# A change to a kernel

A Trainium2 kernel in raw Bass. Each change is traced through the code before it is run; then its result is given, and at the end why.

## The inputs

From the reference program:

~~~python
kernel_name = 'mk_cond_resid_d2_seqx_r8_c2f0b0'
_drawn_inputs = setup_inputs
def setup_inputs(seed: int=0):
    np.random.seed(seed)
    _w = jnp.asarray
    def _rec_inputs():
        import jax
        import jax.numpy as jnp
        _rk = jax.random.key(seed)
        x = -0.000125 + 0.9999 * jax.random.normal(jax.random.fold_in(_rk, 1), (32, 128, 128), jnp.float32)
        _lenS = 128 - jax.random.randint(jax.random.fold_in(_rk, 7), (32,), 0, max(1, 128 // 4) + 1, jnp.int32)
        _lenS2 = 128 - jax.random.randint(jax.random.fold_in(_rk, 8), (32,), 0, max(1, 128 // 4) + 1, jnp.int32)
        cond_1024 = -0.00493535 + 1.00056 * jax.random.normal(jax.random.fold_in(_rk, 11), (32, 128), jnp.float32)
        return (x, cond_1024)
    x, cond_1024 = _rec_inputs()
    def _L0_cond_setup():
        import jax, jax.numpy as jnp
        import numpy as np
        import math
        N, T, D, H = (64, 64, 128, 128)
        key = jax.random.key(seed)
        k1, k2, k3, k4 = jax.random.split(key, 4)
        x = jax.random.normal(k1, (N, T, D), dtype=jnp.float32)
        h0 = jax.random.normal(k2, (N, H), dtype=jnp.float32)
        Wx = jax.random.normal(k3, (D, 4 * H), dtype=jnp.float32) / math.sqrt(D)
        Wh = jax.random.normal(k4, (H, 4 * H), dtype=jnp.float32) / math.sqrt(H)
        b = jnp.zeros((4 * H,), dtype=jnp.float32)
        return {'x': x, 'h0': h0, 'Wx': Wx, 'Wh': Wh, 'b': b}
    _L0_cond_all = _L0_cond_setup()
    _L0_cond_in = {k: v for k, v in _L0_cond_all.items() if k in ('Wx', 'Wh', 'b')}
    del _L0_cond_all
    def _L1_cond_setup():
        import jax, jax.numpy as jnp
        from jax import lax
        import numpy as np
        B, T, U = (64, 64, 128)
        key = jax.random.key(seed)
        k1, k2, k3 = jax.random.split(key, 3)
        x = jax.random.normal(k1, (B, T, U), dtype=jnp.float32)
        h0 = jax.random.normal(k2, (B, U), dtype=jnp.float32)
        limit = float(np.sqrt(6.0 / (2 * U + 2 * U)))
        weight = jax.random.uniform(k3, (2 * U, 2 * U), minval=-limit, maxval=limit, dtype=jnp.float32)
        bias = jnp.zeros((2 * U,), dtype=jnp.float32)
        return {'x': x, 'h0': h0, 'weight': weight, 'bias': bias}
    _L1_cond_all = _L1_cond_setup()
    _L1_cond_in = {k: v for k, v in _L1_cond_all.items() if k in ('weight', 'bias')}
    del _L1_cond_all
    return {'x': x, 'cond_1024': cond_1024, 'L0_cond_Wx': _L0_cond_in['Wx'], 'L0_cond_Wh': _L0_cond_in['Wh'], 'L0_cond_b': _L0_cond_in['b'], 'L1_cond_weight': _L1_cond_in['weight'], 'L1_cond_bias': _L1_cond_in['bias']}
def setup_inputs(seed=0):
    import zlib
    import numpy as np
    out = dict(_drawn_inputs(seed))
    spreads = {'L0_cond_b': (0.0, 0.1), 'L1_cond_bias': (0.0, 0.1)}
    factors = {}
    for name, (base, spread) in spreads.items():
        noise = np.random.default_rng([zlib.crc32(name.encode()), seed]).standard_normal(out[name].shape)
        drawn = base * np.exp(spread * noise) if base else spread * noise
        out[name] = jnp.asarray(drawn.astype(out[name].dtype))
    for name, factor in factors.items():
        out[name] = (out[name] * factor).astype(out[name].dtype)
    return out
~~~

## The kernel

This version passes the check below. Lines that stand in the diff are not repeated here, as marked.

~~~python
import concourse.bass as bass
from concourse import mybir
from contextlib import ExitStack
F32 = mybir.dt.float32
BF16 = mybir.dt.bfloat16
ALU = mybir.AluOpType
ACT = mybir.ActivationFunctionType
P = 128
N = 32
T = 128
# ... lines 11 to 20 stand in the diff
    ctx = ExitStack()
    with ctx:
        def sb(name, shape, dt=F32):
            return ctx.enter_context(nc.sbuf_tensor(name, shape, dt))
        def bank(name):
            return ctx.enter_context(nc.psum_tensor(name, [P, 512], F32))
        def sem(name):
            return ctx.enter_context(nc.semaphore(name))
        x_rows = sb("x_rows", [P, 2, P])
        cond_rows = sb("cond_rows", [N, P])
        wx_raw = sb("wx_raw", [P, NG * P])
        wh_raw = sb("wh_raw", [P, NG * P])
        w1_raw = sb("w1_raw", [P, 2, 2 * P])
# ... lines 34 to 51 stand in the diff
        hT = sb("hT", [P, BODY, N])
        h_rest = sb("h_rest", [P, 2, N])
# ... lines 54 to 59 stand in the diff
        pair1 = sb("pair1", [P, 2, N])
        u_rest = sb("u_rest", [P, 2, N])
        u_low = sb("u_low", [P, 2, N], BF16)
        out_rows = sb("out_rows", [P, 2, P])
# ... lines 64 to 78 stand in the diff
        ifg_ready, o_ready = sem("ifg_ready"), sem("o_ready")
        pair_ready, cell_ready, tanh_c_ready = sem("pair_ready"), sem("cell_ready"), sem("tanh_c_ready")
        h_ready = sem("h_ready")
        a1_summed, acts1_ready = sem("a1_summed"), sem("acts1_ready")
# ... lines 83 to 89 stand in the diff
        def upper(ap):
            return ap.bitcast(BF16).rearrange("p (n two) -> p n two", two=2)[:, :, 1]
        def u_of(j):
            return acts1[:, (j + 1) % BODY, 2, :]
        def a0_group(c):
            return a0[c][:, 0:GS * 3 * N].rearrange("p (t g n) -> p t g n", t=GS, g=3)
        def ao_group(c):
            return ao[c][:, 0:GS * N].rearrange("p (t n) -> p t n", t=GS)
        def a0_step(j):
            o = (j % GS) * 3 * N
            return a0[j // GS % 2][:, o:o + 3 * N]
        def ao_step(j):
            o = (j % GS) * N
            return ao[j // GS % 2][:, o:o + N]
        def a1_step(j):
            o = (j % GS) * 2 * N
            return a1[j // GS % 2][:, o:o + 2 * N]
        def schedule(eng, body):
            body(0, True, False)
            with eng.Fori(BODY, T - BODY, BODY) as s0:
                body(s0, False, False)
# ... lines 111 to 136 stand in the diff
                g0 = s0 // GS if isinstance(s0, int) else s0 // GS
                for c in range(2):
                    s = s0 + c * GS
                    if not (last):
                        sp.wait_ge(x_turned, s + 2 * GS)
                        load_x(g0 + c + 3, (c + 1) % 2) if not (last) else None
                    if not first:
                        sp.wait_ge(out_ready, s - GS)
                        store_out(g0 + c - 2, c)
            body(0, True, False)
            with sp.Fori(BODY, T - 2 * BODY, BODY) as s0:
                body(s0, False, False)
            for s in range(T - 2 * BODY, T, GS):
                g = s // GS
                if g + 3 < GROUPS:
                    sp.wait_ge(x_turned, s + 2 * GS)
                    load_x(g + 3, (g + 1) % 2)
                sp.wait_ge(out_ready, s - GS)
                store_out(g - 2, g % 2)
            for g in range(GROUPS, GROUPS + 2):
# ... lines 157 to 167 stand in the diff
                                 start=True, stop=False, skip_group_check=True)
                nc.tensor.matmul(ao_group(c), bias_lhs[:, :],
# ... lines 170 to 176 stand in the diff
                                 bias_lhs[:, :],
                                 pick[:, NG:NG + 2].unsqueeze(1).unsqueeze(3).to_broadcast([P, GS, 2, N]),
                                 start=True, stop=False, skip_group_check=True)
            def project1(c, q):
# ... lines 181 to 215 stand in the diff
                project1(c, 0)
                project1(c, 1)
# ... lines 218 to 224 stand in the diff
            pe.wait_ge(wx_ready, 1)
# ... lines 226 to 232 stand in the diff
                    other = (c + 1) % 2
# ... lines 234 to 296 stand in the diff
                act.wait_ge(a1_summed, r + 1)
                nc.scalar.activation(acts1[:, b, 0:4:3, :], a1_step(j).rearrange("p (g n) -> p g n", g=2),
# ... lines 299 to 316 stand in the diff
                    layer0(s, j)
                    if not (first and c == 0):
# ... lines 319 to 326 stand in the diff
                layer0(s, j)
# ... lines 328 to 342 stand in the diff
            def then(ins):
# ... lines 344 to 366 stand in the diff
                nc.vector.tensor_tensor(h_rest[:, j % 2, :], hT[:, j % BODY, :], upper(hT[:, j % BODY, :]),
                                        ALU.subtract).then_inc(h_rest_ready, 1)
                dve.wait_ge(h_rest_ready, s + 2)
                nc.vector.tensor_tensor(h_low[:, j % 2, :], h_rest[:, j % 2, :], upper(h_rest[:, j % 2, :]),
                                        ALU.subtract).then_inc(h_low_ready, 1)
            def layer1(r, j):
                b = j % BODY
                dve.wait_ge(acts1_ready, r + 1)
                nc.vector.scalar_tensor_tensor(out=pair1[:, :, :], in0=acts1[:, b, 0:2, :], scalar=1.0,
                                               in1=acts1[:, b, 2:4, :], op0=ALU.add,
                                               op1=ALU.mult).then_inc(pair1_ready, 1)
                dve.wait_ge(pair1_ready, r + 1)
                nc.vector.scalar_tensor_tensor(out=u_of(j), in0=pair1[:, 0, :], scalar=0.5,
                                               in1=pair1[:, 1, :], op0=ALU.mult,
                                               op1=ALU.add).then_inc(u_ready, 1)
                split_u_high(r, j)
            def split_u_high(r, j):
                dve.wait_ge(u_ready, r + 2)
                nc.vector.tensor_tensor(u_rest[:, j % 2, :], u_of(j), upper(u_of(j)),
                                        ALU.subtract).then_inc(u_rest_ready, 1)
            def split_u_low(r, j):
                dve.wait_ge(u_rest_ready, r + 2)
                nc.vector.tensor_tensor(u_low[:, j % 2, :], u_rest[:, j % 2, :], upper(u_rest[:, j % 2, :]),
                                        ALU.subtract).then_inc(u_low_ready, 1)
            def add_layer0(c, t0, t1):
                return nc.vector.scalar_tensor_tensor(
                    out=x1T[:, c, t0:t1, :].rearrange("p t n -> p (t n)"),
                    in0=hT[:, c * GS + t0:c * GS + t1, :].rearrange("p t n -> p (t n)"), scalar=0.5,
                    in1=xT[:, c, t0:t1, :].rearrange("p t n -> p (t n)"), op0=ALU.mult, op1=ALU.add)
            def add_layer1(c, count):
                dve.wait_ge(u_ready, count + 1)
                runs = [(0, GS)] if c == 0 else [(0, GS - 1), (GS - 1, GS)]
                for t0, t1 in runs:
                    j = c * GS + t0 + 1
                    ins = nc.vector.scalar_tensor_tensor(
# ... lines 402 to 490 stand in the diff
            add_layer1(1, T)
_INS = ["x", "cond_1024", "L0_cond_Wx", "L0_cond_Wh", "L0_cond_b", "L1_cond_weight", "L1_cond_bias"]
def kernel(**inputs):
    import numpy as _np
    import concourse.bacc as _bacc
    from concourse import mybir as _mybir
    from concourse.bass_utils import run_bass_kernel_spmd as _run
    nc = _bacc.Bacc("TRN2", target_bir_lowering=False, num_devices=1)
    arrays, args = {}, []
    for name in _INS:
        a = _np.ascontiguousarray(inputs[name])
        arrays[f"in_{name}_dram"] = a
        args.append(nc.dram_tensor(f"in_{name}_dram", a.shape, _mybir.dt.from_np(a.dtype), kind="ExternalInput").ap())
    shape = inputs["x"].shape
    out = nc.dram_tensor("out_0_dram", shape, F32, kind="ExternalOutput").ap()
    two_layer_recurrence(nc, *args, out)
    r = _run(nc, [arrays], core_ids=[0])
    return r.results[0]["out_0_dram"]
~~~

## The check

Each version is built for the chip and then run in the instruction-level simulator with its race detector on. The run must end, and the outputs must be finite and agree with the reference within bounds. A version can fail by a data race, a semaphore race, a deadlock, NaN or inf, wrong values, a read of memory that it has not written, or a refusal by the build. The simulator fills memory that was never written with NaN and refuses most reads of bytes that still belong to an earlier tile. The race detector takes semaphore waits and drains, with what follows from them, as order. Queue order serves between TensorE's matmuls and transposes, except in the row-tile case below; on another engine it does not order a compute instruction's write after an earlier compute instruction's read, whatever the distance. It also counts as data races, when nothing orders them, two engines on one PSUM bank and 32-partition quadrant, reads included; two matmuls from different row tiles of one tiling mode into one bank and quadrant; and two Pool instructions in which different Q7 cores both read or both write the same 16 partitions, the cores being counted from each operand's start partition. A wait on an engine's compute instruction covers its earlier compute instructions. Most reads of SBUF or PSUM bytes last written under another tensor's name are refused, padding included.

## Change 1, to the kernel above

~~~diff
--- before.py
+++ after.py
@@ -11,10 +11,14 @@
 GS = 4
 GROUPS = T // GS
 BODY = 2 * GS
+QUADRANT = 32
+SPLIT_STAGES = 4
+ONE_ROW = 2 * QUADRANT + 6
 LAG = GS
-GATES = ("o", "i", "f", "g")
-SOURCE = {"i": 0, "f": 1, "o": 2, "g": 3}
-NG = len(GATES)
+GATE_I, GATE_F, GATE_O, GATE_G = range(4)
+NG = 4
+IFG = (GATE_I, GATE_F, GATE_G)
+SIGMOIDS = 3
 def two_layer_recurrence(nc, x, h_first, wx, wh, b0, w1, b1, out):
     x_g = x.rearrange("n (g t) d -> g t n d", t=GS)
     out_g = out.rearrange("n (g t) d -> g t n d", t=GS)
@@ -34,18 +38,14 @@
         bias_rows = sb("bias_rows", [P, P])
         wx_s = sb("wx_s", [P, NG, P])
         w1x_s = sb("w1x_s", [P, 2, P])
-        wh_s = sb("wh_s", [P, NG * P])
-        wh_rest = sb("wh_rest", [P, 2, NG * P])
+        wh_rest = sb("wh_rest", [P, NG * P])
         wh_part = sb("wh_part", [P, 3, NG * P], BF16)
-        w1h_s = sb("w1h_s", [P, 2 * P])
-        w1h_rest = sb("w1h_rest", [P, 2, 2 * P])
+        w1h_rest = sb("w1h_rest", [P, 2 * P])
         w1h_part = sb("w1h_part", [P, 3, 2 * P], BF16)
-        rest_mid = sb("rest_mid", [P, P])
-        rest_low = sb("rest_low", [P, P])
-        part = sb("part", [P, 3, P], BF16)
+        bias_rest = sb("bias_rest", [P, P])
         bias_lhs = sb("bias_lhs", [P, P], BF16)
-        pick_sum = sb("pick_sum", [P, 6])
-        pick = sb("pick", [P, 6], BF16)
+        pick_sum = sb("pick_sum", [P, NG + 2])
+        pick = sb("pick", [P, NG + 2], BF16)
         ident = sb("ident", [P, P])
         xT = sb("xT", [P, 2, GS, N])
         x1T = sb("x1T", [P, 2, GS, N])
@@ -54,6 +54,7 @@
         h_low = sb("h_low", [P, 2, N], BF16)
         sumT = sb("sumT", [P, GS, N])
         acts = sb("acts", [P, 2, (NG + 1) * N])
+        acts_blank = sb("acts_blank", [P, 1])
         pair = sb("pair", [P, 2 * N])
         tanh_c = sb("tanh_c", [P, 2, N])
         acts1 = sb("acts1", [P, BODY, 4, N])
@@ -64,15 +65,17 @@
         a0 = [bank(f"a0_{i}") for i in range(2)]
         ao = [bank(f"ao_{i}") for i in range(2)]
         a1 = [bank(f"a1_{i}") for i in range(2)]
-        xT_ps = bank("xT_ps")
-        out_ps = bank("out_ps")
+        turned_ps = bank("turned_ps")
+        xT_ps, out_ps = turned_ps[:, 0:P], turned_ps[:, P:2 * P]
+        cell_ps = bank("cell_ps")
         x_in = [sem(f"x_in{i}") for i in range(2)]
         cond_in = sem("cond_in")
         wx_in, wh_in, w1_in, b_in = sem("wx_in"), sem("wh_in"), sem("w1_in"), sem("b_in")
         out_stored = [sem(f"out_stored{i}") for i in range(2)]
         ident_zero, ident_ready = sem("ident_zero"), sem("ident_ready")
         rows_zero = sem("rows_zero")
-        wx_ready, wh_ready, w1_ready = sem("wx_ready"), sem("wh_ready"), sem("w1_ready")
+        wx_ready = sem("wx_ready")
+        weights_split = sem("weights_split")
         bias_step, bias_ready = sem("bias_step"), sem("bias_ready")
         cond_turned = sem("cond_turned")
         ifg_summed, o_summed = sem("ifg_summed"), sem("o_summed")
@@ -83,7 +86,7 @@
         h_rest_ready, h_low_ready = sem("h_rest_ready"), sem("h_low_ready")
         pair1_ready = sem("pair1_ready")
         u_ready, u_rest_ready, u_low_ready = sem("u_ready"), sem("u_rest_ready"), sem("u_low_ready")
-        split_step = sem("split_step")
+        blank_ready = sem("blank_ready")
         x_turned, xT_ready, x1_ready = sem("x_turned"), sem("xT_ready"), sem("x1_ready")
         sum_ready, out_turned, out_ready = sem("sum_ready"), sem("out_turned"), sem("out_ready")
         block = ctx.enter_context(nc.Block())
@@ -111,26 +114,30 @@
             body(T - BODY, False, True)
         @block.gpsimd
         def _(pool):
+            nc.gpsimd.memset(ident[:, :], 0.0).then_inc(ident_zero, 1)
             nc.gpsimd.memset(bias_rows[:, :], 0.0).then_inc(ident_zero, 1)
-            nc.gpsimd.memset(ident[:, :], 0.0).then_inc(ident_zero, 1)
             pool.wait_ge(ident_zero, 2)
+            nc.gpsimd.affine_select(out=bias_rows[:, :], in_=bias_rows[:, :], compare_op=ALU.not_equal,
+                                    fill=1.0, base=-ONE_ROW, pattern=[[0, P]],
+                                    channel_multiplier=1).then_inc(rows_zero, 1)
             nc.gpsimd.affine_select(out=ident[:, :], in_=ident[:, :], compare_op=ALU.not_equal, fill=1.0,
                                     base=0, pattern=[[-1, P]], channel_multiplier=1).then_inc(ident_ready, 1)
-            nc.gpsimd.affine_select(out=bias_rows[:, :], in_=bias_rows[:, :], compare_op=ALU.not_equal,
-                                    fill=1.0, base=-6, pattern=[[0, P]],
-                                    channel_multiplier=1).then_inc(rows_zero, 1)
+            pool.wait_ge(rows_zero, 1)
+            for q in range(3):
+                r = QUADRANT * q
+                pool.dma_start(bias_rows[r:r + NG, :], b0.rearrange("(g n) -> g n", n=P)).then_inc(b_in, 16)
+                pool.dma_start(bias_rows[r + NG:r + NG + 2, :],
+                               b1.rearrange("(g n) -> g n", n=P)).then_inc(b_in, 16)
         @block.sync
         def _(sp):
             def load_x(g, slot):
-                for t in range(GS):
-                    sp.dma_start(x_rows[t * N:(t + 1) * N, slot, :], x_g[g, t]).then_inc(x_in[slot], 16)
+                sp.dma_start(x_rows[:, slot, :], x_g[g]).then_inc(x_in[slot], 16)
             def store_out(g, slot):
-                for t in range(GS):
-                    sp.dma_start(out_g[g, t], out_rows[t * N:(t + 1) * N, slot, :]).then_inc(out_stored[slot], 16)
+                sp.dma_start(out_g[g], out_rows[:, slot, :]).then_inc(out_stored[slot], 16)
             load_x(0, 0)
             sp.dma_start(wx_raw[:, :], wx).then_inc(wx_in, 16)
+            load_x(1, 1)
             sp.dma_start(w1_raw[:, :, :], w1.rearrange("(h k) n -> k h n", h=2)).then_inc(w1_in, 16)
-            load_x(1, 1)
             sp.wait_ge(x_turned, GS)
             load_x(2, 0)
             def body(s0, first, last):
@@ -157,11 +164,11 @@
                 sp.wait_ge(out_ready, GS * (g - 1))
                 store_out(g - 2, g % 2)
             for c in range(2):
-                sp.wait_ge(out_stored[c], 16 * GS * GROUPS // 2)
+                sp.wait_ge(out_stored[c], 16 * GROUPS // 2)
         @block.tensor
         def _(pe):
             def turn_x(slot):
-                nc.tensor.transpose(xT_ps[:, 0:P], x_rows[:, slot, :], ident[:, :]).then_inc(x_turned, GS)
+                nc.tensor.transpose(xT_ps, x_rows[:, slot, :], ident[:, :]).then_inc(x_turned, GS)
             def bias0(c):
                 nc.tensor.matmul(a0_group(c), bias_lhs[:, :],
                                  pick[:, 1:NG].unsqueeze(1).unsqueeze(3).to_broadcast([P, GS, 3, N]),
@@ -170,7 +177,7 @@
                                  pick[:, 0:1].unsqueeze(1).to_broadcast([P, GS, N]),
                                  start=True, stop=False, skip_group_check=True)
             def project0(c, q):
-                nc.tensor.matmul(a0_group(c)[:, :, q - 1, :] if q else ao_group(c),
+                nc.tensor.matmul(ao_group(c) if q == GATE_O else a0_group(c)[:, :, IFG.index(q), :],
                                  wx_s[:, q, :], xT[:, c, :, :], start=False, stop=False, skip_group_check=True)
             def bias1(c):
                 nc.tensor.matmul(a1[c][:, 0:GS * 2 * N].rearrange("p (t g n) -> p t g n", t=GS, g=2),
@@ -181,35 +188,38 @@
                 nc.tensor.matmul(a1[c][:, 0:GS * 2 * N].rearrange("p (t g n) -> p t g n", t=GS, g=2)[:, :, q, :],
                                  w1x_s[:, q, :], x1T[:, c, :, :], start=False, stop=False,
                                  skip_group_check=True)
-            PRODUCTS = ((0, (0, 1, 2)), (1, (0, 1)), (2, (0,)))
+            PRODUCTS = ((0, 1, 2), (0, 1), (0,))
             def layer0(s, j):
                 prev = (j - 1) % BODY
                 moving = (upper(hT[:, prev, :]), upper(h_rest[:, prev % 2, :]), h_low[:, prev % 2, :])
-                came = (h_ready, h_rest_ready, h_low_ready)
-                for m, weights in PRODUCTS:
-                    pe.wait_ge(came[m], s + 1)
-                    for q in (1, 2, 3, 0):
-                        for w in weights:
-                            mm = nc.tensor.matmul(a0_step(j)[:, (q - 1) * N:q * N] if q else ao_step(j),
-                                                  wh_part[:, w, q * P:(q + 1) * P], moving[m],
-                                                  start=False, stop=(m == 2), skip_group_check=True)
-                        if m == 2 and q == 3:
-                            mm.then_inc(ifg_summed, 1)
-                mm.then_inc(o_summed, 1)
-            def layer1(r, j, between=()):
+                def products(part, gates):
+                    for q in gates:
+                        o = IFG.index(q) * N if q != GATE_O else 0
+                        to = ao_step(j) if q == GATE_O else a0_step(j)[:, o:o + N]
+                        for w in PRODUCTS[part]:
+                            mm = nc.tensor.matmul(to, wh_part[:, w, q * P:(q + 1) * P], moving[part],
+                                                  start=False, stop=(part == 2), skip_group_check=True)
+                    return mm
+                pe.wait_ge(h_ready, s + 1)
+                products(0, IFG)
+                pe.wait_ge(h_rest_ready, s + 1)
+                products(1, IFG)
+                products(0, (GATE_O,))
+                pe.wait_ge(h_low_ready, s + 1)
+                products(2, IFG).then_inc(ifg_summed, 1)
+                products(1, (GATE_O,))
+                products(2, (GATE_O,)).then_inc(o_summed, 1)
+            def layer1(part, r, j):
                 prev = (j - 1) % BODY
-                moving = (upper(u_of(prev)), upper(u_rest[:, prev % 2, :]), u_low[:, prev % 2, :])
-                came = (u_ready, u_rest_ready, u_low_ready)
-                for m, weights in PRODUCTS:
-                    for work in between[m:m + 1]:
-                        work()
-                    pe.wait_ge(came[m], r + 1)
-                    for q in range(2):
-                        for w in weights:
-                            mm = nc.tensor.matmul(a1_step(j)[:, q * N:(q + 1) * N],
-                                                  w1h_part[:, w, q * P:(q + 1) * P], moving[m],
-                                                  start=False, stop=(m == 2), skip_group_check=True)
-                mm.then_inc(a1_summed, 1)
+                moving = (upper(u_of(prev)), upper(u_rest[:, prev % 2, :]), u_low[:, prev % 2, :])[part]
+                pe.wait_ge((u_ready, u_rest_ready, u_low_ready)[part], r + 1)
+                for q in range(2):
+                    for w in PRODUCTS[part]:
+                        mm = nc.tensor.matmul(a1_step(j)[:, q * N:(q + 1) * N],
+                                              w1h_part[:, w, q * P:(q + 1) * P], moving,
+                                              start=False, stop=(part == 2), skip_group_check=True)
+                if part == 2:
+                    mm.then_inc(a1_summed, 1)
             def start_layer1_group(r, c):
                 pe.wait_ge(x1_ready, r + GS)
                 bias1(c)
@@ -218,7 +228,7 @@
             pe.wait_ge(ident_ready, 1)
             pe.wait_ge(cond_in, 16)
             nc.tensor.transpose(out_ps[:, 0:N], cond_rows[:, :], ident[0:N, 0:N]).then_inc(cond_turned, 1)
-            pe.wait_ge(x_in[0], 16 * GS)
+            pe.wait_ge(x_in[0], 16)
             turn_x(0)
             pe.wait_ge(bias_ready, 1)
             bias0(0)
@@ -226,7 +236,7 @@
             pe.wait_ge(xT_ready, GS)
             for q in range(NG):
                 project0(0, q)
-            pe.wait_ge(wh_ready, 1)
+            pe.wait_ge(weights_split, SPLIT_STAGES)
             def body(s0, first, last):
                 for j in range(BODY):
                     s, c, k = s0 + j, j // GS, j % GS
@@ -234,63 +244,65 @@
                     more = not (last and c == 1)
                     layer0(s, j)
                     if k == 0 and more:
-                        pe.wait_ge(x_in[other], 16 * GS // BODY * (s0 + (1 if c else 0) * BODY + BODY) if c else
-                                   16 * GS // BODY * (s0 + BODY))
+                        pe.wait_ge(x_in[other], 16 // BODY * (s0 + (1 if c else 0) * BODY + BODY) if c else
+                                   16 // BODY * (s0 + BODY))
                         turn_x(other)
                     if k == 0 and not (first and c == 0):
                         if first:
-                            pe.wait_ge(w1_ready, 1)
+                            pe.wait_ge(weights_split, 2 * SPLIT_STAGES)
                         start_layer1_group(s - LAG, other)
-                    work = []
+                    r, l = s - LAG, (j - LAG) % BODY
+                    two = not (first and c == 0)
                     if k == 1 and more:
-                        def open_next():
-                            bias0(other)
-                        def project_next(s=s, other=other):
-                            pe.wait_ge(xT_ready, s - 1 + 2 * GS)
-                            project0(other, 1)
-                        work = [open_next, project_next]
+                        bias0(other)
                     if k == 2 and more:
-                        work = [lambda: project0(other, 2)]
+                        project0(other, GATE_F)
                     if k == 3 and more:
-                        work = [lambda: project0(other, 3), lambda: project0(other, 0)]
-                    if first and c == 0:
-                        for w in work:
-                            w()
-                    else:
-                        layer1(s - LAG, (j - LAG) % BODY, work)
-                    if k == 2 and not first:
-                        pe.wait_ge(sum_ready, s - 2 - GS)
-                        nc.tensor.transpose(out_ps[:, 0:P], sumT[:, :, :].rearrange("p t n -> p (t n)"),
+                        project0(other, GATE_G)
+                    if two:
+                        layer1(0, r, l)
+                    if k == 1 and more:
+                        pe.wait_ge(xT_ready, s - 1 + 2 * GS)
+                        project0(other, GATE_I)
+                    if k == 3 and more:
+                        project0(other, GATE_O)
+                    if two:
+                        layer1(1, r, l)
+                        layer1(2, r, l)
+                    if k == 1 and not first:
+                        pe.wait_ge(sum_ready, s - 1 - GS)
+                        nc.tensor.transpose(out_ps, sumT[:, :, :].rearrange("p t n -> p (t n)"),
                                             ident[:, :]).then_inc(out_turned, GS)
             schedule(pe, body)
             start_layer1_group(T - LAG, 1)
             for k in range(GS):
-                layer1(T - LAG + k, GS + k)
+                for part in range(3):
+                    layer1(part, T - LAG + k, GS + k)
             for g in range(GROUPS, GROUPS + 2):
                 pe.wait_ge(sum_ready, GS * (g - 1))
                 if g > GROUPS:
                     pe.wait_ge(out_ready, GS * (g - 2))
-                nc.tensor.transpose(out_ps[:, 0:P], sumT[:, :, :].rearrange("p t n -> p (t n)"),
+                nc.tensor.transpose(out_ps, sumT[:, :, :].rearrange("p t n -> p (t n)"),
                                     ident[:, :]).then_inc(out_turned, GS)
         @block.scalar
         def _(act):
             def copy_xT(c, count):
                 act.wait_ge(x_turned, count)
-                nc.scalar.activation(xT[:, c, :, :].rearrange("p t n -> p (t n)"), xT_ps[:, 0:P],
+                nc.scalar.activation(xT[:, c, :, :].rearrange("p t n -> p (t n)"), xT_ps,
                                      ACT.Copy).then_inc(xT_ready, GS)
             def copy_out(c, count, stored):
                 act.wait_ge(out_turned, count)
                 if stored is not None:
                     act.wait_ge(out_stored[c], stored)
-                nc.scalar.activation(out_rows[:, c, :], out_ps[:, 0:P], ACT.Copy).then_inc(out_ready, GS)
+                nc.scalar.activation(out_rows[:, c, :], out_ps, ACT.Copy).then_inc(out_ready, GS)
             def layer0(s, j):
                 act.wait_ge(ifg_summed, s + 1)
                 nc.scalar.activation(acts[:, j % 2, N:NG * N], a0_step(j),
                                      ACT.Tanh).then_inc(ifg_ready, 1)
                 act.wait_ge(o_summed, s + 1)
                 nc.scalar.activation(acts[:, j % 2, 0:N], ao_step(j), ACT.Tanh).then_inc(o_ready, 1)
-                act.wait_ge(cell_ready, s + 1)
-                nc.scalar.activation(tanh_c[:, j % 2, :], acts[:, (j + 1) % 2, NG * N:(NG + 1) * N], ACT.Tanh,
+                act.wait_ge(cell_ready, 2 * s + 1)
+                nc.scalar.activation(tanh_c[:, j % 2, :], cell_ps[:, (j % 2) * N:(j % 2 + 1) * N], ACT.Tanh,
                                      scale=0.5).then_inc(tanh_c_ready, 1)
             def layer1(r, j):
                 b = j % BODY
@@ -299,18 +311,15 @@
                                      ACT.Tanh)
                 nc.scalar.activation(acts1[:, b, 1, :], a1_step(j)[:, 0:N], ACT.Tanh,
                                      scale=-1.0).then_inc(acts1_ready, 1)
+            act.dma_start(wh_raw[:, :], wh).then_inc(wh_in, 16)
             act.dma_start(cond_rows[:, :], h_first).then_inc(cond_in, 16)
-            act.dma_start(wh_raw[:, :], wh).then_inc(wh_in, 16)
-            act.wait_ge(rows_zero, 1)
-            b0_v = b0.rearrange("(g n) -> g n", n=P)
-            b1_v = b1.rearrange("(g n) -> g n", n=P)
-            for q in range(3):
-                r = 32 * q
-                act.dma_start(bias_rows[r:r + 1, :], b0_v[2:3, :]).then_inc(b_in, 16)
-                act.dma_start(bias_rows[r + 1:r + 3, :], b0_v[0:2, :]).then_inc(b_in, 16)
-                act.dma_start(bias_rows[r + 3:r + 4, :], b0_v[3:4, :]).then_inc(b_in, 16)
-                act.dma_start(bias_rows[r + 4:r + 6, :], b1_v[:, :]).then_inc(b_in, 16)
+            act.wait_ge(blank_ready, 1)
+            nc.scalar.activation(acts_blank[:, :], acts_blank[:, :], ACT.Tanh)
             copy_xT(0, GS)
+            act.wait_ge(wx_in, 16)
+            nc.scalar.activation(wx_s[:, 0:SIGMOIDS, :].rearrange("p g n -> p (g n)"), wx_raw[:, 0:SIGMOIDS * P],
+                                 ACT.Copy, scale=0.5)
+            nc.scalar.activation(wx_s[:, GATE_G, :], wx_raw[:, GATE_G * P:NG * P], ACT.Copy).then_inc(wx_ready, 1)
             def body(s0, first, last):
                 for j in range(BODY):
                     s, c, k = s0 + j, j // GS, j % GS
@@ -319,8 +328,8 @@
                         layer1(s - LAG, (j - LAG) % BODY)
                     if k == 0 and not (last and c == 1):
                         copy_xT((c + 1) % 2, s + 2 * GS)
-                    if k == 3 and not first:
-                        copy_out(c, s - 3 - GS, 16 * GS // BODY * (s0 - BODY))
+                    if k == 2 and not first:
+                        copy_out(c, s - 2 - GS, 16 // BODY * (s0 - BODY))
             body(0, True, False)
             for j in range(BODY):
                 s, c, k = BODY + j, j // GS, j % GS
@@ -328,15 +337,15 @@
                 layer1(s - LAG, (j - LAG) % BODY)
                 if k == 0:
                     copy_xT((c + 1) % 2, s + 2 * GS)
-                if k == 3:
-                    copy_out(c, s - 3 - GS, None)
+                if k == 2:
+                    copy_out(c, s - 2 - GS, None)
             with act.Fori(2 * BODY, T - BODY, BODY) as s0:
                 body(s0, False, False)
             body(T - BODY, False, True)
             for k in range(GS):
                 layer1(T - LAG + k, GS + k)
             for g in range(GROUPS, GROUPS + 2):
-                copy_out(g % 2, GS * (g - 1), 16 * GS * (g // 2 - 1))
+                copy_out(g % 2, GS * (g - 1), 16 * (g // 2 - 1))
         @block.vector
         def _(dve):
             steps = [0]
@@ -344,23 +353,22 @@
                 steps[0] += 1
                 ins.then_inc(bias_step, 1)
                 dve.wait_ge(bias_step, steps[0])
-            def layer0(s, j, after_pair=(), between=()):
-                b, nxt = j % 2, (j + 1) % 2
+            def layer0_products(s, j):
+                b = j % 2
                 dve.wait_ge(ifg_ready, s + 1)
                 nc.vector.scalar_tensor_tensor(out=pair[:, :], in0=acts[:, b, N:3 * N], scalar=1.0,
                                                in1=acts[:, b, 3 * N:5 * N], op0=ALU.add,
                                                op1=ALU.mult).then_inc(pair_ready, 1)
-                for work in after_pair:
-                    work()
+            def layer0_cell(s, j):
                 dve.wait_ge(pair_ready, s + 1)
-                nc.vector.scalar_tensor_tensor(out=acts[:, nxt, NG * N:(NG + 1) * N], in0=pair[:, N:2 * N],
-                                               scalar=0.5, in1=pair[:, 0:N], op0=ALU.mult,
-                                               op1=ALU.add).then_inc(cell_ready, 1)
-                for work in between:
-                    work()
+                for cell in (cell_ps[:, j % 2 * N:(j % 2 + 1) * N], acts[:, (j + 1) % 2, NG * N:(NG + 1) * N]):
+                    nc.vector.scalar_tensor_tensor(out=cell, in0=pair[:, N:2 * N], scalar=0.5,
+                                                   in1=pair[:, 0:N], op0=ALU.mult,
+                                                   op1=ALU.add).then_inc(cell_ready, 1)
+            def layer0_state(s, j):
                 dve.wait_ge(tanh_c_ready, s + 1)
-                nc.vector.scalar_tensor_tensor(out=hT[:, j, :], in0=acts[:, b, 0:N], scalar=1.0,
-                                               in1=tanh_c[:, b, :], op0=ALU.add,
+                nc.vector.scalar_tensor_tensor(out=hT[:, j, :], in0=acts[:, j % 2, 0:N], scalar=1.0,
+                                               in1=tanh_c[:, j % 2, :], op0=ALU.add,
                                                op1=ALU.mult).then_inc(h_ready, 1)
             def split_h(s, j):
                 dve.wait_ge(h_ready, s + 2)
@@ -402,89 +410,89 @@
                         out=sumT[:, t0:t1, :], in0=acts1[:, j % BODY:j % BODY + t1 - t0, 2, :], scalar=0.5,
                         in1=x1T[:, c, t0:t1, :], op0=ALU.mult, op1=ALU.add)
                 ins.then_inc(sum_ready, GS)
+            def split_weights(stage, parts, rest, raw, runs, done):
+                dve.wait_ge(weights_split, done) if done else None
+                if stage == 0:
+                    for a, b, factor in runs:
+                        ins = nc.vector.tensor_scalar(parts[:, 0, a:b], raw[:, a:b], factor, None, ALU.mult)
+                elif stage == 1:
+                    for a, b, factor in runs:
+                        ins = nc.vector.scalar_tensor_tensor(out=rest[:, a:b], in0=raw[:, a:b], scalar=factor,
+                                                             in1=parts[:, 0, a:b], op0=ALU.mult,
+                                                             op1=ALU.subtract)
+                elif stage == 2:
+                    ins = nc.vector.tensor_copy(parts[:, 1, :], rest[:, :])
+                else:
+                    ins = nc.vector.tensor_tensor(parts[:, 2, :], rest[:, :], parts[:, 1, :], ALU.subtract)
+                ins.then_inc(weights_split, 1)
+            nc.vector.memset(acts_blank[:, :], 0.0).then_inc(blank_ready, 1)
             nc.vector.memset(acts[:, 0, NG * N:(NG + 1) * N], 0.0)
-            dve.wait_ge(rows_zero, 1)
-            dve.wait_ge(b_in, 16 * 12)
-            then(nc.vector.tensor_copy(part[:, 0, :], bias_rows[:, :]))
-            then(nc.vector.tensor_tensor(rest_mid[:, :], bias_rows[:, :], part[:, 0, :], ALU.subtract))
-            then(nc.vector.tensor_copy(part[:, 1, :], rest_mid[:, :]))
-            then(nc.vector.tensor_tensor(rest_low[:, :], rest_mid[:, :], part[:, 1, :], ALU.subtract))
-            then(nc.vector.tensor_copy(part[:, 2, :], rest_low[:, :]))
             then(nc.vector.memset(bias_lhs[:, :], 0.0))
-            for q in range(3):
-                r = 32 * q
-                then(nc.vector.tensor_copy(bias_lhs[r:r + 32, :], part[r:r + 32, q, :]))
             dve.wait_ge(ident_ready, 1)
-            then(nc.vector.tensor_tensor(pick_sum[:, :], ident[:, 0:6], ident[:, 32:38], ALU.add))
-            then(nc.vector.tensor_tensor(pick_sum[:, :], pick_sum[:, :], ident[:, 64:70], ALU.add))
-            then(nc.vector.tensor_tensor(pick_sum[:, 4:5], pick_sum[:, 4:5], ident[:, 6:7], ALU.add))
-            then(nc.vector.tensor_copy(pick[:, :], pick_sum[:, :]))
-            then(nc.vector.tensor_scalar(pick[:, 0:3], pick_sum[:, 0:3], 0.5, None, ALU.mult))
-            nc.vector.tensor_scalar(pick[:, 4:5], pick_sum[:, 4:5], 0.5, None, ALU.mult).then_inc(bias_ready, 1)
+            then(nc.vector.tensor_tensor(pick_sum[:, :], ident[:, 0:NG + 2], ident[:, QUADRANT:QUADRANT + NG + 2],
+                                         ALU.add))
+            then(nc.vector.tensor_tensor(pick_sum[:, :], pick_sum[:, :],
+                                         ident[:, 2 * QUADRANT:2 * QUADRANT + NG + 2], ALU.add))
+            then(nc.vector.tensor_tensor(pick_sum[:, NG:NG + 1], pick_sum[:, NG:NG + 1],
+                                         ident[:, ONE_ROW:ONE_ROW + 1], ALU.add))
+            nc.vector.tensor_scalar(pick[:, 0:1], pick_sum[:, GATE_O:GATE_O + 1], 0.5, None, ALU.mult)
+            nc.vector.tensor_scalar(pick[:, 1:3], pick_sum[:, GATE_I:GATE_F + 1], 0.5, None, ALU.mult)
+            nc.vector.tensor_copy(pick[:, 3:4], pick_sum[:, GATE_G:GATE_G + 1])
+            nc.vector.tensor_scalar(pick[:, 4:5], pick_sum[:, 4:5], 0.5, None, ALU.mult)
+            nc.vector.tensor_copy(pick[:, 5:6], pick_sum[:, 5:6])
             dve.wait_ge(cond_turned, 1)
             nc.vector.tensor_scalar(hT[:, BODY - 1, :], out_ps[:, 0:N], 2.0, None, ALU.mult).then_inc(h_ready, 1)
             nc.vector.tensor_scalar(u_of(BODY - 1), out_ps[:, 0:N], 2.0, None, ALU.mult).then_inc(u_ready, 1)
             split_h(-1, BODY - 1)
             split_u_high(-1, BODY - 1)
             split_u_low(-1, BODY - 1)
-            dve.wait_ge(wx_in, 16)
-            for q, name in enumerate(GATES):
-                src = SOURCE[name] * P
-                ins = nc.vector.tensor_scalar(wx_s[:, q, :], wx_raw[:, src:src + P],
-                                              1.0 if name == "g" else 0.5, None, ALU.mult)
-            ins.then_inc(wx_ready, 1)
-            splits = [0]
-            def split_weights(scaled, rest, parts, ready):
-                def step(ins):
-                    splits[0] += 1
-                    ins.then_inc(split_step, 1)
-                    dve.wait_ge(split_step, splits[0])
-                step(nc.vector.tensor_copy(parts[:, 0, :], scaled))
-                step(nc.vector.tensor_tensor(rest[:, 0, :], scaled, parts[:, 0, :], ALU.subtract))
-                step(nc.vector.tensor_copy(parts[:, 1, :], rest[:, 0, :]))
-                nc.vector.tensor_tensor(parts[:, 2, :], rest[:, 0, :], parts[:, 1, :],
-                                        ALU.subtract).then_inc(ready, 1)
-            def scaled_by(dst, src, factor):
-                splits[0] += 1
-                nc.vector.tensor_scalar(dst, src, factor, None, ALU.mult).then_inc(split_step, 1)
             dve.wait_ge(wh_in, 16)
-            for q, name in enumerate(GATES):
-                src = SOURCE[name] * P
-                scaled_by(wh_s[:, q * P:(q + 1) * P], wh_raw[:, src:src + P], 0.5 if name == "g" else 0.25)
-            dve.wait_ge(split_step, splits[0])
-            split_weights(wh_s[:, :], wh_rest, wh_part, wh_ready)
-            dve.wait_ge(w1_in, 16)
-            nc.vector.tensor_scalar(w1x_s[:, 0, :], w1_raw[:, 0, 0:P], 0.5, None, ALU.mult)
-            nc.vector.tensor_copy(w1x_s[:, 1, :], w1_raw[:, 0, P:2 * P])
-            scaled_by(w1h_s[:, 0:P], w1_raw[:, 1, 0:P], 0.25)
-            scaled_by(w1h_s[:, P:2 * P], w1_raw[:, 1, P:2 * P], 0.5)
-            dve.wait_ge(split_step, splits[0])
-            split_weights(w1h_s[:, :], w1h_rest, w1h_part, w1_ready)
+            for stage in range(SPLIT_STAGES):
+                split_weights(stage, wh_part, wh_rest, wh_raw,
+                              ((0, SIGMOIDS * P, 0.25), (SIGMOIDS * P, NG * P, 0.5)), stage)
+            dve.wait_ge(rows_zero, 1)
+            dve.wait_ge(b_in, 16 * 6)
+            then(nc.vector.tensor_copy(bias_lhs[0:3 * QUADRANT, :], bias_rows[0:3 * QUADRANT, :]))
+            then(nc.vector.tensor_tensor(bias_rest[0:2 * QUADRANT, :], bias_rows[0:2 * QUADRANT, :],
+                                         bias_lhs[0:2 * QUADRANT, :], ALU.subtract))
+            then(nc.vector.tensor_copy(bias_lhs[0:2 * QUADRANT, :], bias_rest[0:2 * QUADRANT, :]))
+            then(nc.vector.tensor_tensor(bias_rest[0:QUADRANT, :], bias_rest[0:QUADRANT, :],
+                                         bias_lhs[0:QUADRANT, :], ALU.subtract))
+            nc.vector.tensor_copy(bias_lhs[0:QUADRANT, :], bias_rest[0:QUADRANT, :]).then_inc(bias_ready, 1)
+            def layer1_weights(stage):
+                if stage == 0:
+                    dve.wait_ge(w1_in, 16)
+                    nc.vector.tensor_scalar(w1x_s[:, 0, :], w1_raw[:, 0, 0:P], 0.5, None, ALU.mult)
+                    nc.vector.tensor_copy(w1x_s[:, 1, :], w1_raw[:, 0, P:2 * P])
+                split_weights(stage, w1h_part, w1h_rest, w1_raw[:, 1, :], ((0, P, 0.25), (P, 2 * P, 0.5)),
+                              SPLIT_STAGES + stage)
             def body(s0, first, last):
                 for j in range(BODY):
                     s, c, k = s0 + j, j // GS, j % GS
                     two = not (first and c == 0)
-                    after_pair, between = [], []
+                    r, l = s - LAG, (j - LAG) % BODY
+                    layer0_products(s, j)
                     if two and not (first and j == GS):
-                        after_pair = [lambda: split_u_low(s - LAG - 1, (j - LAG - 1) % BODY)]
+                        split_u_low(r - 1, (l - 1) % BODY)
+                    layer0_cell(s, j)
+                    if k == 0 and not first:
+                        add_layer1(c, s - GS)
                     if k == 3:
-                        def add_first_steps():
-                            dve.wait_ge(xT_ready, s + 1)
-                            dve.wait_ge(h_ready, s + 1)
-                            add_layer0(c, 0, GS - 1)
-                        between = [add_first_steps]
-                    if k == 1 and not first:
-                        between = [lambda: add_layer1(c, s - 1 - GS)]
-                    layer0(s, j, after_pair, between)
+                        dve.wait_ge(xT_ready, s + 1)
+                        dve.wait_ge(h_ready, s + 1)
+                        add_layer0(c, 0, GS - 1)
+                    layer0_state(s, j)
                     split_h(s, j)
                     if k == 3:
                         add_layer0(c, GS - 1, GS).then_inc(x1_ready, GS)
                     if two:
-                        layer1(s - LAG, (j - LAG) % BODY)
+                        layer1(r, l)
+                    else:
+                        layer1_weights(k)
             schedule(dve, body)
             for k in range(GS):
                 split_u_low(T - LAG + k - 1, GS + k - 1)
-                if k == 1:
+                if k == 0:
                     add_layer1(0, T - GS)
                 layer1(T - LAG + k, GS + k)
             dve.wait_ge(out_turned, T - GS)
~~~

### Trace

1. Hunks in order.
- Constants: gate order becomes i, f, o, g; `QUADRANT`, `ONE_ROW` = 70 and `SPLIT_STAGES` = 4 are added.
- SBUF: `wh_s`, `w1h_s`, `rest_mid`, `rest_low` and `part` go; `bias_rest` and `acts_blank` come.
- PSUM: `xT_ps` and `out_ps` become column ranges of one bank, `turned_ps`; `cell_ps` is new.
- Semaphores: `weights_split` replaces `wh_ready`, `w1_ready` and `split_step`; `blank_ready` is new.
- Pool: the one-row base moves to 70, and six bias DMAs move here.
- SP: x loads and output stores become one DMA per group.
- PE: products are reordered, `layer1` is split into three parts, and the output transpose moves to k = 1.
- ACT: it scales `wx_s`, runs a blank Tanh, copies out at k = 2 and reads the cell from `cell_ps`.
- DVE: it writes the cell twice, splits weights in stages, splits the bias in place and moves `add_layer1` to k = 0.

2. Space. The banks are a0 (2), ao (2), a1 (2), `turned_ps` and `cell_ps`, which makes 8 of 8. SBUF shrinks overall, so it is not a concern.

3. DMA counts. A group load now gives 16. PE at s0 = 0, c = 0 waits `16 // BODY * (s0 + BODY)` = 16 on `x_in[1]`, met by `load_x(1, 1)`. At c = 1 it waits 2 * 16 = 32 on `x_in[0]`, met by groups 0 and 2. At s0 = 8, c = 0 it waits 32 on `x_in[1]`, met by groups 1 and 3. `copy_out` at s0 = 16 waits 16 on `out_stored[c]`, which is group c's store. The final wait is 16 * 16 = 256, for 16 stores per slot. All counts agree.

4. DMA shapes. `x_rows[:, slot, :]` is [128, 128] and `x_g[g]` is [4, 32, 128]. The element counts and their order match: row t*32 + n on both sides. Whether the builder accepts differing ranks is not shown by any printed line, and the Trainium skill does not say. It remains a small risk of refusal.

5. Bias. Pool fills row 70 with 1.0, waits `rows_zero`, then writes rows 0-5, 32-37 and 64-69 with six DMAs. DVE waits `16 * 6` = 96. `bias_lhs[0:96]` takes the high part, then rows 0-63 the second part and rows 0-31 the third. So rows 64-95 hold high, 32-63 middle and 0-31 low. `then` waits between dependent steps. Row 70 stays exactly 1.0, and `pick` column 4 selects it. The `pick` writes precede `bias_ready` on DVE, and that wait covers earlier instructions. The arithmetic is sound.

6. Weights. Layer 0 stages leave `weights_split` at 4, which PE awaits before step 0. Stages 4 to 7 run at k = 0..3 of the first group and reach 8. PE awaits 8 before the first layer 1 group. Each stage waits for the preceding count; `w1x_s` is written before count 5. ACT writes `wx_s` after `wx_in` 16, and PE awaits `wx_ready`.

7. Does the second cell write reach the next product safely? DVE writes `cell_ps` (count 2s+1), then `acts` (2s+2). The next `layer0_products` reads `acts[:, b, 3 * N:5 * N]`. Between them DVE runs `dve.wait_ge(h_ready, s + 2)` on its own later state write, and a wait on an engine's compute instruction covers its earlier compute instructions. ACT waits 2s+1, which is the PSUM write.

8. Could DVE write `cell_ps` for s+1 while ACT reads it for s? The write for s+1 follows `ifg_ready` s+2. ACT issues that activation after its tanh for s, so the increment covers the read. It is closed.

9. The shared `turned_ps` bank in the loop. PE `turn_x(other)` writes it at k = 0; ACT `copy_xT` reads it and raises `xT_ready`. PE awaits `xT_ready, s - 1 + 2 * GS` at k = 1 before the output transpose, so that transpose follows the read. ACT `copy_out` reads at k = 2, before ACT's layer 0 work at k = 3. The next `turn_x` comes after PE's wait for `h_ready` of the k = 3 state, which depends on ACT's `tanh_c_ready` at k = 3, issued after `copy_out`. The steady state is ordered. In the last half-body there is no `turn_x`, and the tail transposes wait `out_ready` where g > GROUPS.

10. The same bank at the start. PE runs:
`nc.tensor.transpose(out_ps[:, 0:N], cond_rows...).then_inc(cond_turned, 1)`
`pe.wait_ge(x_in[0], 16)`
`turn_x(0)`
DVE runs `dve.wait_ge(cond_turned, 1)` and then reads `out_ps[:, 0:N]` twice, for `hT` and `u_of(BODY - 1)`. Does anything order `turn_x(0)` against those reads? `x_in[0]` comes from `load_x(0, 0)`, the first thing SP issues, with no wait on DVE. PE's first wait that follows the DVE reads is `bias_ready`, after `turn_x(0)`. In the other direction, `cond_turned` is raised by the earlier transpose only, so it does not cover `turn_x(0)`. DVE's other waits before the reads are `bias_step` and `ident_ready`, which say nothing of it. The printed PE prologue runs unbroken from the `cond_in` wait to `bias0(0)`, so no hidden line can intervene there.

11. Footprints. `turn_x(0)` writes columns 0-127 on 128 partitions; DVE reads columns 128-159 on 128 partitions. The bytes are disjoint, but both lie in one 2 KiB bank and in all four quadrants. The Trainium skill's PSUM page states that different engines accessing one bank and quadrant collide even at disjoint columns. Earlier, `xT_ps` and `out_ps` were separate banks, so the same missing wait was harmless.

12. A second pair: ACT `copy_xT(0, GS)` waits `x_turned` 4 and reads the same bank. `blank_ready` is raised before the DVE reads, so this ACT read is also unordered with them, and reads against reads count.

13. Other places. `add_layer1` at k = 0 waits `u_ready` s - GS + 1, which covers layer 1 states through s - GS - 1. `sumT` is read by PE at k = 1, and DVE rewrites it a group later, behind increments from later PE work. These close.

14. Weighing. No wait cycle appears and the arithmetic holds. The unordered PE write against the DVE reads in `turned_ps` at the start exists on every schedule as a missing order. A shape refusal is possible but unsupported. The forecast is a PSUM bank data race.

Verdict before the run: it fails with a data race (chance of passing: 4 in 100).

### Result

The version failed with a data race.

~~~text
PsumBankConflict: PSUM bank conflict (core 0): DVE READ(turned_ps) and the earlier PE WRITE(turned_ps) both use PSUM bank 6, partitions 0-31, and nothing orders them: the earlier instruction is PE instruction #2 and engine DVE is only synchronized with PE instructions through #1.
Prior Instruction I-149 :  PE Matmult out=[dt.float32@turned_ps_set:[[512, 128], [1, 128]]] in=[dt.float32@ident_set:[[128, 128], [1, 128]], dt.float32@x_rows_set:[[256, 128], [1, 128]]] start_tensor_calc=True stop_tensor_calc=True is_transpose=True tile_size=(128, 128) tile_position=(0, 0)  update:S[x_turned]+=4
Current Instruction I-1713 : DVE TensorScalarPtr wait:S[cond_turned]>=1 out=[dt.float32@hT_set+224:[[256, 128], [1, 32]]] in=[dt.float32@turned_ps_set+128:[[512, 128], [1, 32]], 2] op0=AluOpType.mult reverse0=False op1=AluOpType.bypass reverse1=False apply_transpose=False is_tensor_scalar_addr=False is_scalar_tensor_tensor=False is_tensor_tensor_scan=False negate_second_output=False  update:S[h_ready]++1
~~~

## Trying a fix

Steps 10 and 11 name this fault: I-149 is `turn_x(0)`, PE instruction #2, while I-1713's `cond_turned` wait covers PE only through #1. The DVE reads must finish first; `u_ready` 1 covers both, and through `x_turned` also closes step 12's ACT read.

~~~diff
--- before.py
+++ after.py
@@ -230,4 +230,5 @@
             nc.tensor.transpose(out_ps[:, 0:N], cond_rows[:, :], ident[0:N, 0:N]).then_inc(cond_turned, 1)
             pe.wait_ge(x_in[0], 16)
+            pe.wait_ge(u_ready, 1)
             turn_x(0)
             pe.wait_ge(bias_ready, 1)
~~~

`u_ready` first rises on the second DVE read of `out_ps`, so both reads precede `turn_x(0)` and the ACT copy behind it. Before that increment DVE needs only `bias_step`, `ident_ready` and `cond_turned`, none of which needs `turn_x(0)`, so no deadlock arises. Later `u_ready` increments follow the counted one. The remaining risk is a second fault, such as the uncounted second `cell_ready` increment or a later bank overlap, but the loop orders appear closed. Chance of passing: 84 in 100.

The patched version passed the check.

The run confirms that ordering `turn_x(0)` after both DVE reads removes the conflict, and no other fault showed; the patched version was not run on a chip. The patch cures the fault. The try says that the DVE reads must finish first; an order the other way, with both reads after `turn_x(0)` and `copy_xT(0, GS)`, would also satisfy the rule. The patch gives up the overlap of `turn_x(0)` and `copy_xT(0, GS)` with DVE's setup up to those reads, and ACT's scaling of `wx_s` waits behind the copy. The shared bank stays.

## Why change 1 failed

The deciding rule is that two engines on one PSUM bank and 32-partition quadrant need an order even at disjoint columns. The check enforces it, and the Trainium skill's PSUM page states it for the hardware. Before the change the separate banks `xT_ps` and `out_ps` protected these lines.

On a chip, the failing version could be harmed: if the accesses overlap in time, the PSUM page gives `PSUM_COLLISION` and mostly wrong read data. No chip run is shown.

The trace in hindsight. The forecast was right. Step 10 decided it, and step 11 added that disjoint columns of one bank still collide. The second pair, in step 12, is not named by the message and was not run alone; in the patched version it is ordered, because `copy_xT(0, GS)` waits for `x_turned`, which `turn_x(0)` raises after PE's wait on `u_ready`. Step 4's doubt about differing DMA ranks is settled for the build: the failing version was built and its instructions were checked, and the patched version with the same loads passed.

To carry over. When PSUM tensors that had separate banks are merged into one, check every pair of accesses by different engines across the merged parts that share a 32-partition quadrant, the one-time setup before the loop included, for an order that follows from waits or drains, even where the columns are disjoint.
